# Variance pass of stage two: squares split between ScalarE and a TensorE Gram matrix, with smaller first and last output parts and no GpSimd drain after stage one

A Trainium2 kernel in raw Bass, reviewed for correctness before it was run.

## The reference

~~~python
import numpy as np
import jax
import jax.numpy as jnp
def _softmax(x, axis=-1):
    return jax.nn.softmax(x, axis=axis)
def _gelu(x):
    return jax.nn.gelu(x, approximate=True)
def _silu(x):
    return jax.nn.silu(x)
def _sigmoid(x):
    return jax.nn.sigmoid(x)
def _layernorm(x, axis=-1, eps=1e-05):
    m = jnp.mean(x, axis=axis, keepdims=True)
    v = jnp.var(x, axis=axis, keepdims=True)
    return (x - m) / jnp.sqrt(v + eps)
def _scatter_add(tgt, idx, src, axis=0):
    return tgt.at[idx].add(src)
def _segment_sum(src, seg, n):
    return jax.ops.segment_sum(src, seg, n)
kernel_name = 'mk_gnn_preln_d1_gnn_r64_0878eb'
def setup_inputs(seed: int=0):
    np.random.seed(seed)
    _w = jnp.asarray
    def _rec_inputs():
        import jax
        import jax.numpy as jnp
        _gk = jax.random.key(seed)
        x = -0.000202 + 1 * jax.random.normal(jax.random.fold_in(_gk, 1), (100000, 64), jnp.float32)
        src = jax.random.randint(jax.random.fold_in(_gk, 2), (25000,), 0, 100000, jnp.int32)
        dst = jax.random.randint(jax.random.fold_in(_gk, 3), (25000,), 0, 100000, jnp.int32)
        _o = jnp.argsort(dst, stable=True)
        src = src[_o]
        dst = dst[_o]
        edge_attr_32 = 0.000189758 + 1.00013 * jax.random.normal(jax.random.fold_in(_gk, 11), (25000, 32), jnp.float32)
        return (x, src, dst, edge_attr_32)
    x, src, dst, edge_attr_32 = _rec_inputs()
    def _L0_gnn_setup():
        import jax, jax.numpy as jnp
        import numpy as np
        N_NODES = 100000
        N_EDGES = 25000
        NODE_F = 64
        EDGE_F = 32
        BN_EPS = 1e-05
        key = jax.random.key(seed)
        ks = jax.random.split(key, 8)
        in_dim = 2 * NODE_F + EDGE_F
        scale = 1.0 / np.sqrt(in_dim)
        return {'node_attrs': jax.random.normal(ks[0], (N_NODES, NODE_F), jnp.float32), 'edge_index': jax.random.randint(ks[1], (2, N_EDGES), 0, N_NODES, jnp.int64), 'edge_attrs': jax.random.normal(ks[2], (N_EDGES, EDGE_F), jnp.float32), 'W_f': jax.random.normal(ks[3], (in_dim, NODE_F), jnp.float32) * scale, 'b_f': jnp.zeros((NODE_F,), jnp.float32), 'W_s': jax.random.normal(ks[4], (in_dim, NODE_F), jnp.float32) * scale, 'b_s': jnp.zeros((NODE_F,), jnp.float32), 'gamma': jnp.ones((NODE_F,), jnp.float32), 'beta': jnp.zeros((NODE_F,), jnp.float32)}
    _L0_gnn_all = _L0_gnn_setup()
    _L0_gnn_in = {k: v for k, v in _L0_gnn_all.items() if k in ('W_f', 'b_f', 'W_s', 'b_s', 'gamma', 'beta')}
    del _L0_gnn_all
    return {'x': x, 'src': src, 'dst': dst, 'edge_attr_32': edge_attr_32, 'L0_gnn_W_f': _L0_gnn_in['W_f'], 'L0_gnn_b_f': _L0_gnn_in['b_f'], 'L0_gnn_W_s': _L0_gnn_in['W_s'], 'L0_gnn_b_s': _L0_gnn_in['b_s'], 'L0_gnn_gamma': _L0_gnn_in['gamma'], 'L0_gnn_beta': _L0_gnn_in['beta']}
def reference(x, src, dst, edge_attr_32, L0_gnn_W_f, L0_gnn_b_f, L0_gnn_W_s, L0_gnn_b_s, L0_gnn_gamma, L0_gnn_beta):
    import jax
    import jax.numpy as jnp
    def _L0_gnn_ref(node_attrs, edge_index, edge_attrs, W_f, b_f, W_s, b_s, gamma, beta):
        import jax, jax.numpy as jnp
        import numpy as np
        N_NODES = 100000
        N_EDGES = 25000
        NODE_F = 64
        EDGE_F = 32
        BN_EPS = 1e-05
        source, target = (edge_index[0], edge_index[1])
        x_i = node_attrs[source]
        x_j = node_attrs[target]
        z = jnp.concatenate([x_i, x_j, edge_attrs], axis=-1)
        h = jax.nn.sigmoid(z @ W_f + b_f) * jax.nn.softplus(z @ W_s + b_s)
        message = jax.ops.segment_sum(h, source, num_segments=node_attrs.shape[0])
        mean = jnp.mean(message, axis=0)
        var = jnp.mean((message - mean) ** 2, axis=0)
        normed = (message - mean) * jax.lax.rsqrt(var + BN_EPS) * gamma + beta
        return node_attrs + normed
    edge_index = jnp.stack([src, dst])
    h = jnp.maximum(_layernorm(x, axis=-1), 0.0)
    x = x + _L0_gnn_ref(h, edge_index, edge_attr_32, L0_gnn_W_f, L0_gnn_b_f, L0_gnn_W_s, L0_gnn_b_s, L0_gnn_gamma, L0_gnn_beta)
    return x
_drawn_inputs = setup_inputs
def setup_inputs(seed=0):
    import zlib
    import numpy as np
    out = dict(_drawn_inputs(seed))
    spreads = {'L0_gnn_b_f': (0.0, 0.8),
     'L0_gnn_b_s': (0.0, 0.8),
     'L0_gnn_gamma': (1.0, 0.2),
     'L0_gnn_beta': (0.0, 0.1)}
    factors = {}
    for name, (base, spread) in spreads.items():
        noise = np.random.default_rng([zlib.crc32(name.encode()), seed]).standard_normal(out[name].shape)
        drawn = base * np.exp(spread * noise) if base else spread * noise
        out[name] = jnp.asarray(drawn.astype(out[name].dtype))
    for name, factor in factors.items():
        out[name] = (out[name] * factor).astype(out[name].dtype)
    return out
~~~

## The kernel before

This version passed the check below.

Parts that the change does not touch are left out, as marked.

~~~python
from contextlib import ExitStack
import concourse.bass as bass
from concourse import mybir
F32 = mybir.dt.float32
BF16 = mybir.dt.bfloat16
I32 = mybir.dt.int32
ALU = mybir.AluOpType
ACT = mybir.ActivationFunctionType
AX = mybir.AxisListType
P = 128
NODES, EDGES, F, EF = 100000, 25000, 64, 32
EPS = 1e-5
TILES = 4
GATHERED = 2 * TILES
BULK = 16
ROWS = GATHERED + BULK
E_COLS = EDGES // P
E_REST = EDGES - P * E_COLS
ALL_TILES = E_COLS + 1
GROUPS = ALL_TILES // TILES
LAST = GROUPS - 1
N_ROWS = NODES // P
N_REST = NODES - P * N_ROWS
LAST_ROWS = N_ROWS - BULK * LAST
UNROLL = 6
ITERS = LAST // UNROLL
SKEW = 4
STEPS = GROUPS + SKEW
SLOTS = 3
SPILL = 19
KEPT_ROWS = (GROUPS - SPILL) * BULK
ACC_LAG = 7
ZERO_PARTS = 16
ZERO_AHEAD = 4
DUMP = (TILES + 1) * P
assert ALL_TILES == TILES * GROUPS and ITERS * UNROLL == LAST and UNROLL % SLOTS == 0
assert 0 < LAST_ROWS < BULK
assert (SPILL + 1 + SKEW) % UNROLL == 0
S_BLK = 32
K_BLK = 32
BLOCKS = [(r, min(S_BLK, SPILL * BULK - r)) for r in range(0, SPILL * BULK, S_BLK)]
SPILLED_BLOCKS = len(BLOCKS)
BLOCKS += [(r, min(K_BLK, N_ROWS - r)) for r in range(SPILL * BULK, N_ROWS, K_BLK)]
NB = len(BLOCKS)
M_BUFS = 9
SQ_ROWS = 16
SQ_BUFS = 3
Y_ROWS = 32
BANK_ROWS = 8
SPLIT = 3
class Group:
    def __init__(self, it, off):
        self.it, self.off = it, off
    def back(self, n):
        return Group(self.it, self.off - n)
    @property
    def known(self):
        return isinstance(self.it, int)
    @property
    def n(self):
        return self.it * UNROLL + self.off
    def slot(self, ring):
        return self.off % ring
    def uses(self, ring):
        return self.it * (UNROLL // ring) + self.off // ring
    def exists(self):
        return not self.known or 0 <= self.n < GROUPS
    def nodes(self):
        return not self.known or SKEW <= self.n < STEPS
    @property
    def first_row(self):
        return 0 if self.exists() else GATHERED
    @property
    def end_row(self):
        return ROWS if self.nodes() else GATHERED
def wait_group(eng, sem, g, per=1):
    if not g.known or g.n >= 0:
        eng.wait_ge(sem, per * (g.n + 1) if per > 1 else g.n + 1)
def in_steps(g):
    return not g.known or 0 <= g.n < STEPS
def run_groups(eng, step, extra):
    for u in range(UNROLL):
# ... lines 83 to 88 left out
def build(nc, x, src, dst, ea, w_f, b_f, w_s, b_s, gamma, beta, out, msgs, y_spill):
# ... lines 90 to 93 left out
    with ExitStack() as outer:
        def sem(name):
            return outer.enter_context(nc.semaphore(name))
        def keep(name, shape, dt=F32):
            return outer.enter_context(nc.sbuf_tensor(name, shape, dt))
        y_kept = keep("y_kept", [P, KEPT_ROWS, F])
        ones = keep("ones", [P, P])
        ident = keep("ident", [P, P])
        eps_col = keep("eps_col", [P, 1])
        one_col = keep("one_col", [P, 1])
        msg_sum = keep("msg_sum", [P, F])
        stage_one(nc, sem, x, src, dst, ea, w_f, b_f, w_s, b_s, msgs, y_spill,
                  x_rows, ea_tiles, m_rows, y_kept, ones, ident, eps_col, one_col, msg_sum)
        stage_two(nc, sem, msgs, y_spill, gamma, beta, out, m_rows, out_rows,
                  y_kept, ones, ident, eps_col, msg_sum)
def stage_one(nc, sem, x, src, dst, ea, w_f, b_f, w_s, b_s, msgs, y_spill,
              x_rows, ea_tiles, m_rows, y_kept, ones, ident, eps_col, one_col, msg_sum):
    with ExitStack() as ctx:
        def sb(name, shape, dt=F32):
            return ctx.enter_context(nc.sbuf_tensor(name, shape, dt))
        def ps(name, shape):
            return ctx.enter_context(nc.psum_tensor(name, shape, F32))
# ... lines 116 to 181 left out
        ea_copied = sem("ea_copied")
        z_turned = sem("z_turned")
        z_copied = sem("z_copied")
        v_done = sem("v_done")
        spl_steps = sem("spl_steps")
        spl_done = sem("spl_done")
        soft_done = sem("soft_done")
        gate_done = sem("gate_done")
        msg_done = sem("msg_done")
        src_spread = sem("src_spread")
        same_done = sem("same_done")
        same_steps = sem("same_steps")
        not_later_done = sem("not_later_done")
        later_done = sem("later_done")
        comb_done = sem("comb_done")
        comb_copied = sem("comb_copied")
        gap_done = sem("gap_done")
        moved_done = sem("moved_done")
        target_done = sem("target_done")
        accumulated = sem("accumulated")
        slots_free = sem("slots_free")
        sum_started = sem("sum_started")
        sum_kept = sem("sum_kept")
        X_LAST, EA_LAST = 2, 3
        block = ctx.enter_context(nc.Block())
        @block.sync
        def _(sp):
            for c, v in enumerate((src, dst)):
                sp.dma_start(ids[:, c, 0:E_COLS],
                             v[0:P * E_COLS].rearrange("(p t) -> p t", p=P)).then_inc(ids_loaded, 16)
                sp.dma_start(ids[0:E_REST, c, E_COLS:ALL_TILES],
                             v[P * E_COLS:EDGES].rearrange("(p t) -> p t", t=1)).then_inc(ids_loaded, 16)
                sp.dma_start(ids[E_REST:P, c, E_COLS:ALL_TILES],
                             v[0:P - E_REST].rearrange("(p t) -> p t", t=1)).then_inc(ids_loaded, 16)
            def load_nodes(g):
                slot = g.slot(SLOTS)
                wait_group(sp, y_done, g.back(SLOTS))
                if g.known and g.n == STEPS - 1:
                    sp.dma_start(xg[:, slot, GATHERED:GATHERED + LAST_ROWS, :],
                                 x_rows[:, BULK * LAST:N_ROWS, :]).then_inc(x_loaded[slot], 16)
                    sp.dma_start(xg[0:N_REST, slot, GATHERED + LAST_ROWS, :],
                                 x[P * N_ROWS:NODES, :]).then_inc(x_loaded[slot], 16)
                else:
                    sp.dma_start(xg[:, slot, GATHERED:ROWS, :],
                                 x_rows[:, bass.ds((g.n - SKEW) * BULK, BULK), :]).then_inc(x_loaded[slot], 16)
            def load_edges(g):
                slot = g.slot(SLOTS)
                wait_group(sp, ea_turned, g.back(SLOTS))
                if g.known and g.n == LAST:
                    sp.dma_start(eas[:, slot, 0:TILES - 1, :],
                                 ea_tiles[:, E_COLS - TILES + 1:E_COLS, :]).then_inc(ea_loaded[slot], 16)
                    sp.dma_start(eas[0:E_REST, slot, TILES - 1, :],
                                 ea[P * E_COLS:EDGES, :]).then_inc(ea_loaded[slot], 16)
                    sp.dma_start(eas[E_REST:P, slot, TILES - 1, :],
                                 ea[0:P - E_REST, :]).then_inc(ea_loaded[slot], 16)
                else:
                    sp.dma_start(eas[:, slot, :, :],
                                 ea_tiles[:, bass.ds(g.n * TILES, TILES), :]).then_inc(ea_loaded[slot], 16)
            def load(g):
                if g.nodes():
                    load_nodes(g)
                if g.exists():
                    load_edges(g)
            run_groups(sp, load, SKEW)
        @block.gpsimd
        def _(pool):
            pool.sem_inc(slots_free, UNROLL - 1)
            pool.memset(ident[:, :], 0.0).then_inc(masks_set, 1)
            pool.memset(upto[:, :], 1.0).then_inc(masks_set, 1)
            pool.wait_ge(masks_set, 2)
            pool.affine_select(out=ident[:, :], in_=ident[:, :], compare_op=ALU.not_equal, fill=1.0,
                               base=0, pattern=[[-1, P]], channel_multiplier=1).then_inc(masks_made, 1)
            pool.affine_select(out=upto[:, :], in_=upto[:, :], compare_op=ALU.is_ge, fill=0.0,
                               base=0, pattern=[[-1, P]], channel_multiplier=1).then_inc(masks_made, 1)
            def gather(g):
                slot = g.slot(SLOTS)
                for j in range(TILES):
                    for c in range(2):
                        pool.indirect_dma_start(
                            xg[:, slot, 2 * j + c, :], None, x,
                            bass.IndirectOffsetOnAxis(ap=gidx[:, g.slot(UNROLL), c, j:j + 1], axis=0),
                        ).then_inc(gathered[slot], 16)
            def accumulate(g):
                wait_group(pool, comb_copied, g)
                wait_group(pool, target_done, g)
                wait_group(pool, accumulated, g.back(1), 16 * TILES)
                pool.sem_inc(slots_free, 1)
                for j in range(TILES):
                    pool.indirect_dma_start(
                        msgs, bass.IndirectOffsetOnAxis(ap=target[:, g.slot(UNROLL), j:j + 1], axis=0),
                        comb[:, g.slot(UNROLL), j, :], None, compute_op=ALU.add,
                    ).then_inc(accumulated, 16)
            def step(g):
                if not g.known or g.n < GROUPS:
                    wait_group(pool, staged, g)
                    wait_group(pool, centred, g.back(SLOTS))
                    pool.sem_inc(gathers_begun, 1)
                    gather(g)
                if g.known and g.n == ACC_LAG:
                    pool.wait_ge(table_zeroed, 16 * (ZERO_PARTS + 2))
                if g.back(ACC_LAG).exists():
# ... lines 283 to 292 left out
        def _(dve):
# ... lines 294 to 300 left out
            dve.wait_ge(masks_made, 2)
            dve.tensor_reduce(small[:, 0:1], upto[:, :], AX.X, ALU.add).then_inc(prep, 1)
            dve.wait_ge(prep, 1)
            for j in range(TILES):
# ... lines 305 to 313 left out
            dve.tensor_scalar(src_f[:, E_COLS:ALL_TILES], small[:, 3:4], small[:, 1:2], small[:, 2:3],
                              ALU.mult, ALU.add).then_inc(prep, 1)
            dve.wait_ge(prep, 4)
            dve.tensor_copy(own[:, 0, :], src_f[:, 0:TILES]).then_inc(own_staged, 1)
# ... lines 318 to 323 left out
            def sums(g):
# ... lines 325 to 327 left out
                if g.nodes():
                    extra = 16 * (X_LAST - 1) if g.known and g.n == STEPS - 1 else 0
                    dve.wait_ge(x_loaded[slot], 16 * (g.uses(SLOTS) - len(range(slot, SKEW, SLOTS))) + 16 + extra)
                wait_group(dve, centred, g.back(1))
                dve.tensor_reduce(row_sum[:, rows], xg[:, slot, rows, :], AX.X, ALU.add).then_inc(summed, 1)
            def centre(g):
                wait_group(dve, summed, g)
# ... lines 335 to 343 left out
            def sum_squares(g):
                wait_group(dve, squared, g)
                wait_group(dve, lnv_done, g.back(1))
                rows = slice(g.first_row, g.end_row)
                dve.tensor_reduce(row_ssq[:, rows], sq[:, rows, :], AX.X, ALU.add).then_inc(ssq_done, 1)
            def count_not_later(g):
                wait_group(dve, src_spread, g)
                wait_group(dve, later_done, g.back(1))
                for b in range(TILES):
                    ins = dve.scalar_tensor_tensor(
                        out=not_later[:, b, :], in0=ps_src[:, b, :], scalar=own[:, g.slot(UNROLL), b:b + 1],
                        in1=upto[:, :], op0=ALU.is_equal, op1=ALU.mult, accum_out=no_later[:, b:b + 1])
                ins.then_inc(not_later_done, 1)
            def targets(g):
                rows = own[:, g.slot(UNROLL), :]
# ... lines 359 to 361 left out
                wait_group(dve, moved_done, g.back(1))
                dve.tensor_tensor(gap[:, :], dump_row[:, :], rows, ALU.subtract).then_inc(gap_done, 1)
                wait_group(dve, later_done, g)
                wait_group(dve, gap_done, g)
                wait_group(dve, target_done, g.back(1))
                dve.scalar_tensor_tensor(out=moved[:, :], in0=later[:, :], scalar=0.5, in1=gap[:, :],
                                         op0=ALU.is_gt, op1=ALU.mult).then_inc(moved_done, 1)
                wait_group(dve, moved_done, g)
                wait_group(dve, slots_free, g)
                dve.tensor_tensor(target[:, g.slot(UNROLL), :], moved[:, :], rows, ALU.add).then_inc(target_done, 1)
            def softplus(g):
                wait_group(dve, spl_done, g)
                wait_group(dve, msg_done, g.back(1))
                wait_group(dve, gate_done, g.back(1))
                dve.scalar_tensor_tensor(out=soft[:, :, :], in0=ps_v[g.slot(2)][:, :, :], scalar=0.0, in1=spl[:, :, :],
                                         op0=ALU.max, op1=ALU.add).then_inc(soft_done, 1)
            def normalise(g):
                wait_group(dve, rstd_done, g)
                rows = slice(g.first_row, g.end_row)
                h = xc[:, g.slot(2), rows, :]
                dve.scalar_tensor_tensor(out=h, in0=h, scalar=0.0,
                                         in1=row_rstd[:, rows].unsqueeze(2)
                                         .to_broadcast([P, g.end_row - g.first_row, F]),
                                         op0=ALU.max, op1=ALU.mult).then_inc(h_done, 1)
            def residual(g, spill):
                if not g.nodes():
# ... lines 388 to 393 left out
                dve.tensor_tensor(y_kept[:, bass.ds(row, BULK), :], xc[:, g.slot(2), GATHERED:ROWS, :],
                                  xg[:, g.slot(SLOTS), GATHERED:ROWS, :], ALU.add).then_inc(y_done, 1)
            def message(g):
                wait_group(dve, gate_done, g)
                wait_group(dve, comb_done, g.back(1))
                dve.tensor_tensor(msg[:, :, :], gate[:, :, :], soft[:, :, F:2 * F], ALU.mult).then_inc(msg_done, 1)
            def step(g, spill):
                if g.back(3).exists():
# ... lines 402 to 420 left out
            dve.tensor_scalar(w_e[:, :, 0:F], w_e[:, :, 0:F], -1.0, None, ALU.mult)
            dve.tensor_scalar(b_row[:, :, 0:F], b_row[:, :, 0:F], -1.0, None, ALU.mult).then_inc(prep, 1)
            for u in range(1, UNROLL):
                step(Group(0, u), True)
# ... lines 425 to 434 left out
        def _(act):
# ... lines 436 to 451 left out
            def square(g):
                wait_group(act, centred, g)
                wait_group(act, ssq_done, g.back(1))
                rows = slice(g.first_row, g.end_row)
                act.activation(sq[:, rows, :], xc[:, g.slot(2), rows, :], ACT.Square).then_inc(squared, 1)
            def rstd(g):
                wait_group(act, ssq_done, g)
# ... lines 459 to 463 left out
                wait_group(act, h_done, g.back(1))
                act.activation(row_rstd[:, rows], row_lnv[:, rows], ACT.Exp, scale=-0.5).then_inc(rstd_done, 1)
            def gates(g):
                wait_group(act, soft_done, g)
# ... lines 468 to 483 left out
            def same_source(g):
                wait_group(act, src_spread, g)
                wait_group(act, comb_done, g.back(1))
                for b in range(TILES):
                    ins = act.activation(same[:, b, b:TILES, :], ps_src[:, b:TILES, :], ACT.Abs, scale=-1.0,
                                         bias=own[:, g.slot(UNROLL), b:b + 1])
                ins.then_inc(same_steps, 1)
                wait_group(act, same_steps, g)
                wait_group(act, later_done, g.back(1))
                for b in range(TILES):
                    ins = act.activation(same[:, b, b:TILES, :], same[:, b, b:TILES, :], ACT.Relu, scale=-1.0,
                                         bias=one_col[:, 0:1], accum_out=matches[:, b:b + 1])
                ins.then_inc(same_done, 1)
            def copy_comb(g):
                wait_group(act, comb_done, g)
# ... lines 499 to 546 left out
            act.wait_ge(spilled, 16 * SPILL)
        @block.tensor
        def _(pe):
            pe.wait_ge(masks_made, 2)
            pe.wait_ge(consts, 1)
            pe.wait_ge(prep, 5)
            pe.matmul(ps_sum[:, :], zeros[:, 0:P], zeros[:, 0:F], start=True, stop=True,
                      skip_group_check=True).then_inc(sum_started, 1)
            def turn_edges(g):
                extra = 16 * (EA_LAST - 1) if g.known and g.n == LAST else 0
                pe.wait_ge(ea_loaded[g.slot(SLOTS)], 16 * g.uses(SLOTS) + 16 + extra)
                wait_group(pe, ea_copied, g.back(1))
                pe.transpose(ps_e[:, :], eas[:, g.slot(SLOTS), :, :].rearrange("p t f -> p (t f)"),
                             ident[:, :]).then_inc(ea_turned, 1)
            def spread_sources(g):
                wait_group(pe, same_done, g.back(1))
                wait_group(pe, not_later_done, g.back(1))
                wait_group(pe, own_staged, g)
                for j in range(TILES):
                    ins = pe.matmul(ps_src[:, j, :], own[:, g.slot(UNROLL), j:j + 1].to_broadcast([P, P]),
                                    ident[:, :], start=True, stop=True)
                ins.then_inc(src_spread, 1)
            def turn_z(g):
                wait_group(pe, h_done, g)
                wait_group(pe, z_copied, g.back(1))
                for j in range(TILES):
                    ins = pe.transpose(ps_z[:, j, :],
                                       xc[:, g.slot(2), 2 * j:2 * j + 2, :].rearrange("p c f -> p (c f)"),
                                       ident[:, :])
                ins.then_inc(z_turned, 1)
            def products(g):
                wait_group(pe, soft_done, g.back(2))
                v = ps_v[g.slot(2)]
                wait_group(pe, ea_copied, g)
                wait_group(pe, z_copied, g)
                pe.matmul(v[:, :, :].rearrange("p t f -> p (t f)"), ones[0:1, :],
                          b_row[0:1, :, :].rearrange("p t f -> p (t f)"), start=True, stop=True)
                for j in range(TILES):
                    pe.matmul(v[:, j, :], ea_t[:, :], w_e[:, j, :], start=False, stop=True,
                              skip_group_check=True)
                    ins = pe.matmul(v[:, j, :], z_t[:, j, :], w_z[:, :], start=False, stop=True,
                                    skip_group_check=True)
                ins.then_inc(v_done, 1)
            def combine(g):
                wait_group(pe, same_done, g)
                wait_group(pe, msg_done, g)
                wait_group(pe, comb_copied, g.back(1))
                for j in range(TILES):
                    for b in range(j + 1):
                        pe.matmul(ps_c[:, j, :], same[:, b, j, :], msg[:, b, :], start=(b == 0), stop=(b == j))
                last = g.known and g.n == LAST
                for j in range(TILES):
                    w = real if last and j == TILES - 1 else ones
                    ins = pe.matmul(ps_sum[:, :], w[:, :], msg[:, j, :], start=False, stop=True, skip_group_check=True)
                ins.then_inc(comb_done, 1)
            def step(g):
                if g.back(3).exists():
# ... lines 604 to 606 left out
                    turn_z(g.back(1))
                    products(g.back(1))
                    spread_sources(g.back(1))
            run_groups(pe, step, 3)
def stage_two(nc, sem, msgs, y_spill, gamma, beta, out, m_rows, out_rows, y_kept, ones, ident, eps_col, msg_sum):
    with ExitStack() as ctx:
        def sb(name, shape, dt=F32):
            return ctx.enter_context(nc.sbuf_tensor(name, shape, dt))
        m_buf = sb("m_buf", [P, M_BUFS, max(n for _, n in BLOCKS), F])
        m_rest = sb("m_rest", [N_REST, F])
        sq_acc = sb("sq_acc", [P, SQ_ROWS, F])
        sq_row = sb("sq_row", [P, F])
        gam = sb("gam", [P, F])
        bet = sb("bet", [P, F])
        mean = sb("mean", [P, F])
        mean2 = sb("mean2", [P, F])
        var = sb("var", [P, F])
        lnv = sb("lnv", [P, F])
        scale = sb("scale", [P, F])
        shift = sb("shift", [P, F])
        part = sb("part", [P, SPLIT, F], BF16)
        left = sb("left", [P, SPLIT, F])
        shift_row = sb("shift_row", [P, F], BF16)
        ones_b = sb("ones_b", [SPLIT, P], BF16)
        ps_all = ctx.enter_context(nc.psum_tensor("ps_all", [P, 2 * Y_ROWS, F], F32))
        ps_sq = [ps_all[:, i * SQ_ROWS:(i + 1) * SQ_ROWS, :] for i in range(SQ_BUFS)]
        ps_tot = ps_all[:, SQ_BUFS * SQ_ROWS, :]
        ps_y = [ps_all[:, i * Y_ROWS:(i + 1) * Y_ROWS, :] for i in range(2)]
        m_loaded = [sem(f"m_loaded{i}") for i in range(M_BUFS)]
        rest_loaded = sem("rest_loaded")
        affine_loaded = sem("affine_loaded")
        y_loaded = [sem(f"y_loaded{i}") for i in range(SPILLED_BLOCKS)]
        block_squared = sem("block_squared")
        part_squared = sem("part_squared")
        part_cleared = sem("part_cleared")
        part_added = sem("part_added")
        acc_reduced = sem("acc_reduced")
        total_ready = sem("total_ready")
        var_ready = sem("var_ready")
        ln_ready = sem("ln_ready")
        rstd_ready = sem("rstd_ready")
        chain = sem("chain")
        shift_ready = sem("shift_ready")
        split_done = sem("split_done")
        scaled = sem("scaled")
        y_summed = sem("y_summed")
        added = sem("added")
        rest_done = sem("rest_done")
        stored = [sem(f"stored{i}") for i in range(M_BUFS)]
        rest_stored = sem("rest_stored")
        parts = [(b, r, min(SQ_ROWS, n - r)) for b, (_, n) in enumerate(BLOCKS) for r in range(0, n, SQ_ROWS)]
        REST = -1
        parts.insert(parts.index((M_BUFS, 0, SQ_ROWS)), (REST, 0, 1))
        def rows_of(part, data):
            b, _, n = part
            return data[0:N_REST, 0:1, :] if b == REST else data[:, 0:n, :]
        held = list(range(NB - M_BUFS, NB))
        order = held + list(range(SPILLED_BLOCKS, NB - M_BUFS)) + list(range(SPILLED_BLOCKS))
        assert len(order) == NB
        rest_row = (LAST - SPILL) * BULK + LAST_ROWS
        def buf_of(i):
            return order[i] % M_BUFS if i < M_BUFS else order[i % M_BUFS] % M_BUFS
        def loads_of(i):
            b = buf_of(i)
            return len([k for k in range(NB) if k % M_BUFS == b]) + len(
                [k for k in range(M_BUFS, i + 1) if buf_of(k) == b])
        def stores_of(i):
            return len([k for k, _, _ in y_parts if k <= i and buf_of(k) == buf_of(i)])
        def y_of(b):
            r0, n = BLOCKS[b]
            if b >= SPILLED_BLOCKS:
                return y_kept[:, r0 - SPILL * BULK:r0 - SPILL * BULK + n, :]
            return y_kept[:, b * S_BLK:b * S_BLK + n, :]
        takes = {}
        for b in range(SPILLED_BLOCKS):
            lo, hi = b * S_BLK, b * S_BLK + BLOCKS[b][1]
            over = [i for i, k in enumerate(order) if k >= SPILLED_BLOCKS
                    and BLOCKS[k][0] - SPILL * BULK < hi and BLOCKS[k][0] - SPILL * BULK + BLOCKS[k][1] > lo]
            takes[b] = max(over)
        def part_rows(i):
            return Y_ROWS // 2 if i in (0, 1, NB - 1) else Y_ROWS
        y_parts = [(i, r, min(part_rows(i), BLOCKS[b][1] - r)) for i, b in enumerate(order)
                   for r in range(0, BLOCKS[b][1], part_rows(i))]
        def sums_of(i):
            return len([k for k, _, _ in y_parts if k <= i])
        block = ctx.enter_context(nc.Block())
        @block.sync
        def _(sp):
            for b, (r0, n) in enumerate(BLOCKS):
                if b == M_BUFS:
                    sp.dma_start(m_rest[:, :], msgs[P * N_ROWS:NODES, :]).then_inc(rest_loaded, 16)
                    for to, row in ((gam, gamma), (bet, beta)):
                        sp.dma_start(to[:, :], row.rearrange("(a f) -> a f", a=1).to_broadcast([P, F])
                                     ).then_inc(affine_loaded, 16)
                if b >= M_BUFS:
                    sp.wait_ge(block_squared, b - M_BUFS + 1)
                sp.dma_start(m_buf[:, b % M_BUFS, 0:n, :], m_rows[:, r0:r0 + n, :]).then_inc(m_loaded[b % M_BUFS], 16)
            for i in range(M_BUFS, NB):
                b = order[i]
                r0, n = BLOCKS[b]
                if b < SPILLED_BLOCKS:
                    sp.wait_ge(y_summed, sums_of(takes[b]))
                    sp.dma_start(y_of(b), y_spill[:, r0:r0 + n, :]).then_inc(y_loaded[b], 16)
                sp.wait_ge(stored[buf_of(i)], 16 * stores_of(i - M_BUFS))
                sp.dma_start(m_buf[:, buf_of(i), 0:n, :], m_rows[:, r0:r0 + n, :]).then_inc(m_loaded[buf_of(i)], 16)
        @block.scalar
        def _(act):
            for k, (b, r, n) in enumerate(parts):
                if k >= SQ_BUFS:
                    act.wait_ge(part_added, k - SQ_BUFS + 1)
                if b == REST:
                    act.wait_ge(rest_loaded, 16)
                    act.activation(ps_sq[k % SQ_BUFS][0:N_REST, 0, :], m_rest[:, :], ACT.Square
                                   ).then_inc(part_squared, 1)
                    continue
                if r == 0:
                    act.wait_ge(m_loaded[b % M_BUFS], 16 * (b // M_BUFS + 1))
                ins = act.activation(ps_sq[k % SQ_BUFS][:, 0:n, :], m_buf[:, b % M_BUFS, r:r + n, :], ACT.Square)
                ins.then_inc(part_squared, 1)
                if r + n == BLOCKS[b][1]:
                    act.wait_ge(part_squared, k + 1)
                    act.sem_inc(block_squared, 1)
            act.wait_ge(var_ready, 1)
            act.activation(lnv[:, :], var[:, :], ACT.Ln, bias=eps_col[:, 0:1]).then_inc(ln_ready, 1)
            act.wait_ge(ln_ready, 1)
            act.activation(var[:, :], lnv[:, :], ACT.Exp, scale=-0.5).then_inc(rstd_ready, 1)
            for k, (i, r, n) in enumerate(y_parts):
                r0 = BLOCKS[order[i]][0] + r
                act.wait_ge(added, k + 1)
                act.dma_start(out_rows[:, r0:r0 + n, :], m_buf[:, buf_of(i), r:r + n, :]).then_inc(stored[buf_of(i)], 16)
            act.wait_ge(rest_done, 3)
            act.dma_start(out[P * N_ROWS:NODES, :], m_rest[:, :]).then_inc(rest_stored, 16)
            for k in range(M_BUFS):
                last = max(i for i in range(NB) if buf_of(i) == k)
                act.wait_ge(stored[k], 16 * stores_of(last))
            act.wait_ge(rest_stored, 16)
        @block.tensor
        def _(pe):
            pe.wait_ge(acc_reduced, 1)
            pe.matmul(ps_tot, ones[:, :], sq_row[:, :], start=True, stop=True).then_inc(total_ready, 1)
            def add_rows(k):
                i, r, n = y_parts[k]
                for c in range(0, n, BANK_ROWS):
                    w = min(BANK_ROWS, n - c)
                    pe.matmul(ps_y[k % 2][:, c:c + w, :], ident[:, :], y_of(order[i])[:, r + c:r + c + w, :],
                              start=True, stop=False, skip_group_check=True)
            def add_shift(k):
                _, _, n = y_parts[k]
                for c in range(0, n, BANK_ROWS):
                    w = min(BANK_ROWS, n - c)
                    ins = pe.matmul(ps_y[k % 2][:, c:c + w, :], ones_b[:, :],
                                    shift_row[0:SPLIT, :].unsqueeze(1).to_broadcast([SPLIT, w, F]),
                                    start=False, stop=True, skip_group_check=True)
                ins.then_inc(y_summed, 1)
            pe.wait_ge(var_ready, 1)
            add_rows(0)
            pe.wait_ge(split_done, SPLIT)
            add_shift(0)
            add_rows(1)
            add_shift(1)
            for k in range(2, len(y_parts)):
                b = order[y_parts[k][0]]
                if b < SPILLED_BLOCKS:
                    pe.wait_ge(y_loaded[b], 16)
                pe.wait_ge(added, k - 1)
                add_rows(k)
                add_shift(k)
        @block.vector
        def _(dve):
            dve.memset(ones_b[:, :], 1.0)
            dve.memset(sq_acc[:, :, :], 0.0).then_inc(part_cleared, 1)
            dve.wait_ge(part_cleared, 1)
            for k, part_k in enumerate(parts):
                dve.wait_ge(part_squared, k + 1)
                if k:
                    dve.wait_ge(part_added, k)
                total = rows_of(part_k, sq_acc)
                dve.tensor_tensor(total, total, rows_of(part_k, ps_sq[k % SQ_BUFS]), ALU.add).then_inc(part_added, 1)
            dve.wait_ge(part_added, len(parts))
            dve.tensor_reduce(sq_row[:, :], sq_acc[:, :, :].rearrange("p r f -> p f r"), AX.X,
                              ALU.add).then_inc(acc_reduced, 1)
            dve.tensor_scalar(mean[:, :], msg_sum[:, :], 1.0 / NODES, None, ALU.mult).then_inc(chain, 1)
            dve.wait_ge(chain, 1)
            dve.tensor_tensor(mean2[:, :], mean[:, :], mean[:, :], ALU.mult).then_inc(chain, 1)
            dve.wait_ge(chain, 2)
            dve.wait_ge(total_ready, 1)
            dve.scalar_tensor_tensor(out=var[:, :], in0=ps_tot, scalar=1.0 / NODES, in1=mean2[:, :],
                                     op0=ALU.mult, op1=ALU.subtract).then_inc(var_ready, 1)
            dve.wait_ge(rstd_ready, 1)
            dve.wait_ge(affine_loaded, 32)
            dve.tensor_tensor(scale[:, :], var[:, :], gam[:, :], ALU.mult).then_inc(chain, 1)
            dve.wait_ge(chain, 3)
            dve.tensor_tensor(mean2[:, :], mean[:, :], scale[:, :], ALU.mult).then_inc(chain, 1)
            dve.wait_ge(chain, 4)
            dve.tensor_tensor(shift[:, :], bet[:, :], mean2[:, :], ALU.subtract).then_inc(shift_ready, 1)
            dve.wait_ge(shift_ready, 1)
            for k in range(SPLIT):
                dve.tensor_copy(part[:, k, :], shift[:, :] if k == 0 else left[:, k, :]).then_inc(chain, 1)
                dve.wait_ge(chain, 5 + 2 * k)
                if k < SPLIT - 1:
                    dve.tensor_tensor(left[:, k + 1, :], shift[:, :] if k == 0 else left[:, k, :], part[:, k, :],
                                      ALU.subtract).then_inc(chain, 1)
                    dve.wait_ge(chain, 6 + 2 * k)
            for k in range(SPLIT):
                if k == 0:
                    ins = dve.tensor_scalar(shift_row[:, :], part[:, k, :], ident[:, k:k + 1], None, ALU.mult)
                else:
                    ins = dve.scalar_tensor_tensor(out=shift_row[:, :], in0=part[:, k, :], scalar=ident[:, k:k + 1],
                                                   in1=shift_row[:, :], op0=ALU.mult, op1=ALU.add)
                ins.then_inc(split_done, 1)
                dve.wait_ge(split_done, k + 1)
            for k, (i, r, n) in enumerate(y_parts):
                m = m_buf[:, buf_of(i), r:r + n, :]
                dve.wait_ge(m_loaded[buf_of(i)], 16 * loads_of(i))
                dve.tensor_tensor(m, m, scale[:, :].unsqueeze(1).to_broadcast([P, n, F]), ALU.mult).then_inc(scaled, 1)
                dve.wait_ge(scaled, k + 1)
                dve.wait_ge(y_summed, k + 1)
                dve.tensor_tensor(m, m, ps_y[k % 2][:, 0:n, :], ALU.add).then_inc(added, 1)
            dve.tensor_tensor(m_rest[:, :], m_rest[:, :], scale[0:N_REST, :], ALU.mult).then_inc(rest_done, 1)
            dve.wait_ge(rest_done, 1)
            dve.tensor_tensor(m_rest[:, :], m_rest[:, :], y_kept[0:N_REST, rest_row, :], ALU.add).then_inc(rest_done, 1)
            dve.wait_ge(rest_done, 2)
            dve.tensor_tensor(m_rest[:, :], m_rest[:, :], shift[0:N_REST, :], ALU.add).then_inc(rest_done, 1)
_INS = ["x", "src", "dst", "edge_attr_32", "L0_gnn_W_f", "L0_gnn_b_f", "L0_gnn_W_s", "L0_gnn_b_s",
        "L0_gnn_gamma", "L0_gnn_beta"]
def kernel(**inputs):
    import numpy as _np
    import concourse.bacc as _bacc
    from concourse.bass_utils import run_bass_kernel_spmd as _run
    nc = _bacc.Bacc("TRN2", target_bir_lowering=False, num_devices=1)
    arrays, args = {}, []
    for name in _INS:
        a = _np.ascontiguousarray(inputs[name])
        arrays[f"in_{name}_dram"] = a
        args.append(nc.dram_tensor(f"in_{name}_dram", a.shape, mybir.dt.from_np(a.dtype), kind="ExternalInput").ap())
    out = nc.dram_tensor("out_dram", (NODES, F), F32, kind="ExternalOutput").ap()
    msgs = nc.dram_tensor("msgs_dram", (NODES + DUMP, F), F32, kind="Internal").ap()
    y_spill = nc.dram_tensor("y_spill_dram", (P, SPILL * BULK, F), F32, kind="Internal").ap()
    build(nc, *args, out, msgs, y_spill)
    r = _run(nc, [arrays], core_ids=[0])
    return r.results[0]["out_dram"]
~~~

## The change

The sum of squares over all message rows was bound by ScalarE squaring into PSUM and VectorE adding. The change leaves up to 20 rows of each block on that path and gives the rest to TensorE, which accumulates a 128x128 Gram matrix of row pairs. The diagonal of that matrix is masked with `ident` and folded into `ps_tot` by two matmuls against `ones`. Finer output parts at both ends of the y pass and a stage-one block without a GpSimd drain are meant to shorten the start and the tail.

~~~diff
--- before.py
+++ after.py
@@ -42,10 +42,11 @@
 SPILLED_BLOCKS = len(BLOCKS)
 BLOCKS += [(r, min(K_BLK, N_ROWS - r)) for r in range(SPILL * BULK, N_ROWS, K_BLK)]
 NB = len(BLOCKS)
 M_BUFS = 9
-SQ_ROWS = 16
-SQ_BUFS = 3
+SQ_ROWS = 20
+SQ_BUFS = 2
+SQ_SPAN = 24
 Y_ROWS = 32
 BANK_ROWS = 8
 SPLIT = 3
 class Group:
@@ -202,9 +203,9 @@
         slots_free = sem("slots_free")
         sum_started = sem("sum_started")
         sum_kept = sem("sum_kept")
         X_LAST, EA_LAST = 2, 3
-        block = ctx.enter_context(nc.Block())
+        block = ctx.enter_context(nc.Block(no_gpsimd_drain=True))
         @block.sync
         def _(sp):
             for c, v in enumerate((src, dst)):
                 sp.dma_start(ids[:, c, 0:E_COLS],
@@ -627,21 +628,25 @@
         part = sb("part", [P, SPLIT, F], BF16)
         left = sb("left", [P, SPLIT, F])
         shift_row = sb("shift_row", [P, F], BF16)
         ones_b = sb("ones_b", [SPLIT, P], BF16)
+        gram_diag = sb("gram_diag", [P, 2, F])
         ps_all = ctx.enter_context(nc.psum_tensor("ps_all", [P, 2 * Y_ROWS, F], F32))
-        ps_sq = [ps_all[:, i * SQ_ROWS:(i + 1) * SQ_ROWS, :] for i in range(SQ_BUFS)]
-        ps_tot = ps_all[:, SQ_BUFS * SQ_ROWS, :]
+        ps_sq = [ps_all[:, i * SQ_SPAN:i * SQ_SPAN + SQ_ROWS, :] for i in range(SQ_BUFS)]
+        ps_tot = ps_all[:, SQ_BUFS * SQ_SPAN, :]
+        ps_gram = ps_all[:, SQ_BUFS * SQ_SPAN + BANK_ROWS:SQ_BUFS * SQ_SPAN + BANK_ROWS + 2, :].rearrange(
+            "p r f -> p (r f)")
         ps_y = [ps_all[:, i * Y_ROWS:(i + 1) * Y_ROWS, :] for i in range(2)]
         m_loaded = [sem(f"m_loaded{i}") for i in range(M_BUFS)]
         rest_loaded = sem("rest_loaded")
         affine_loaded = sem("affine_loaded")
         y_loaded = [sem(f"y_loaded{i}") for i in range(SPILLED_BLOCKS)]
         block_squared = sem("block_squared")
-        part_squared = sem("part_squared")
-        part_cleared = sem("part_cleared")
-        part_added = sem("part_added")
+        acc_cleared = sem("acc_cleared")
+        block_added = sem("block_added")
         acc_reduced = sem("acc_reduced")
+        block_crossed = sem("block_crossed")
+        diag_taken = sem("diag_taken")
         total_ready = sem("total_ready")
         var_ready = sem("var_ready")
         ln_ready = sem("ln_ready")
         rstd_ready = sem("rstd_ready")
@@ -653,14 +658,11 @@
         added = sem("added")
         rest_done = sem("rest_done")
         stored = [sem(f"stored{i}") for i in range(M_BUFS)]
         rest_stored = sem("rest_stored")
-        parts = [(b, r, min(SQ_ROWS, n - r)) for b, (_, n) in enumerate(BLOCKS) for r in range(0, n, SQ_ROWS)]
-        REST = -1
-        parts.insert(parts.index((M_BUFS, 0, SQ_ROWS)), (REST, 0, 1))
-        def rows_of(part, data):
-            b, _, n = part
-            return data[0:N_REST, 0:1, :] if b == REST else data[:, 0:n, :]
+        def squared_rows(b):
+            n = BLOCKS[b][1]
+            return BANK_ROWS if b == NB - 1 else min(SQ_ROWS, n)
         held = list(range(NB - M_BUFS, NB))
         order = held + list(range(SPILLED_BLOCKS, NB - M_BUFS)) + list(range(SPILLED_BLOCKS))
         assert len(order) == NB
         rest_row = (LAST - SPILL) * BULK + LAST_ROWS
@@ -683,9 +685,9 @@
             over = [i for i, k in enumerate(order) if k >= SPILLED_BLOCKS
                     and BLOCKS[k][0] - SPILL * BULK < hi and BLOCKS[k][0] - SPILL * BULK + BLOCKS[k][1] > lo]
             takes[b] = max(over)
         def part_rows(i):
-            return Y_ROWS // 2 if i in (0, 1, NB - 1) else Y_ROWS
+            return {0: BANK_ROWS, 1: Y_ROWS // 2, NB - 2: BANK_ROWS, NB - 1: BANK_ROWS}.get(i, Y_ROWS)
         y_parts = [(i, r, min(part_rows(i), BLOCKS[b][1] - r)) for i, b in enumerate(order)
                    for r in range(0, BLOCKS[b][1], part_rows(i))]
         def sums_of(i):
             return len([k for k, _, _ in y_parts if k <= i])
@@ -699,8 +701,9 @@
                         sp.dma_start(to[:, :], row.rearrange("(a f) -> a f", a=1).to_broadcast([P, F])
                                      ).then_inc(affine_loaded, 16)
                 if b >= M_BUFS:
                     sp.wait_ge(block_squared, b - M_BUFS + 1)
+                    sp.wait_ge(block_crossed, b - M_BUFS + 1)
                 sp.dma_start(m_buf[:, b % M_BUFS, 0:n, :], m_rows[:, r0:r0 + n, :]).then_inc(m_loaded[b % M_BUFS], 16)
             for i in range(M_BUFS, NB):
                 b = order[i]
                 r0, n = BLOCKS[b]
@@ -710,23 +713,15 @@
                 sp.wait_ge(stored[buf_of(i)], 16 * stores_of(i - M_BUFS))
                 sp.dma_start(m_buf[:, buf_of(i), 0:n, :], m_rows[:, r0:r0 + n, :]).then_inc(m_loaded[buf_of(i)], 16)
         @block.scalar
         def _(act):
-            for k, (b, r, n) in enumerate(parts):
-                if k >= SQ_BUFS:
-                    act.wait_ge(part_added, k - SQ_BUFS + 1)
-                if b == REST:
-                    act.wait_ge(rest_loaded, 16)
-                    act.activation(ps_sq[k % SQ_BUFS][0:N_REST, 0, :], m_rest[:, :], ACT.Square
-                                   ).then_inc(part_squared, 1)
-                    continue
-                if r == 0:
-                    act.wait_ge(m_loaded[b % M_BUFS], 16 * (b // M_BUFS + 1))
-                ins = act.activation(ps_sq[k % SQ_BUFS][:, 0:n, :], m_buf[:, b % M_BUFS, r:r + n, :], ACT.Square)
-                ins.then_inc(part_squared, 1)
-                if r + n == BLOCKS[b][1]:
-                    act.wait_ge(part_squared, k + 1)
-                    act.sem_inc(block_squared, 1)
+            for b in range(NB):
+                n = squared_rows(b)
+                if b >= SQ_BUFS:
+                    act.wait_ge(block_added, b - SQ_BUFS + 1)
+                act.wait_ge(m_loaded[b % M_BUFS], 16 * (b // M_BUFS + 1))
+                act.activation(ps_sq[b % SQ_BUFS][:, 0:n, :], m_buf[:, b % M_BUFS, 0:n, :], ACT.Square
+                               ).then_inc(block_squared, 1)
             act.wait_ge(var_ready, 1)
             act.activation(lnv[:, :], var[:, :], ACT.Ln, bias=eps_col[:, 0:1]).then_inc(ln_ready, 1)
             act.wait_ge(ln_ready, 1)
             act.activation(var[:, :], lnv[:, :], ACT.Exp, scale=-0.5).then_inc(rstd_ready, 1)
@@ -741,10 +736,25 @@
                 act.wait_ge(stored[k], 16 * stores_of(last))
             act.wait_ge(rest_stored, 16)
         @block.tensor
         def _(pe):
-            pe.wait_ge(acc_reduced, 1)
-            pe.matmul(ps_tot, ones[:, :], sq_row[:, :], start=True, stop=True).then_inc(total_ready, 1)
+            def cross(rows, w, start):
+                return pe.matmul(ps_gram[0:w, 0:w], rows, rows, start=start, stop=True, skip_group_check=True)
+            for b in range(NB):
+                pe.wait_ge(m_loaded[b % M_BUFS], 16 * (b // M_BUFS + 1))
+                n = BLOCKS[b][1]
+                ins = None
+                for r in range(squared_rows(b), n, 2):
+                    w = min(2, n - r)
+                    ins = cross(m_buf[:, b % M_BUFS, r:r + w, :].rearrange("p r f -> p (r f)"), w * F,
+                                b == 0 and r == squared_rows(0))
+                if ins is None:
+                    pe.sem_inc(block_crossed, 1)
+                else:
+                    ins.then_inc(block_crossed, 1)
+                if b == M_BUFS:
+                    pe.wait_ge(rest_loaded, 16)
+                    cross(m_rest[:, :], F, False)
             def add_rows(k):
                 i, r, n = y_parts[k]
                 for c in range(0, n, BANK_ROWS):
                     w = min(BANK_ROWS, n - c)
@@ -757,9 +767,14 @@
                     ins = pe.matmul(ps_y[k % 2][:, c:c + w, :], ones_b[:, :],
                                     shift_row[0:SPLIT, :].unsqueeze(1).to_broadcast([SPLIT, w, F]),
                                     start=False, stop=True, skip_group_check=True)
                 ins.then_inc(y_summed, 1)
-            pe.wait_ge(var_ready, 1)
+            pe.wait_ge(acc_reduced, 1)
+            pe.matmul(ps_tot, ones[:, :], sq_row[:, :], start=True, stop=False)
+            pe.wait_ge(diag_taken, 1)
+            for c in range(2):
+                ins = pe.matmul(ps_tot, ones[:, :], gram_diag[:, c, :], start=False, stop=(c == 1))
+            ins.then_inc(total_ready, 1)
             add_rows(0)
             pe.wait_ge(split_done, SPLIT)
             add_shift(0)
             add_rows(1)
@@ -773,22 +788,26 @@
                 add_shift(k)
         @block.vector
         def _(dve):
             dve.memset(ones_b[:, :], 1.0)
-            dve.memset(sq_acc[:, :, :], 0.0).then_inc(part_cleared, 1)
-            dve.wait_ge(part_cleared, 1)
-            for k, part_k in enumerate(parts):
-                dve.wait_ge(part_squared, k + 1)
-                if k:
-                    dve.wait_ge(part_added, k)
-                total = rows_of(part_k, sq_acc)
-                dve.tensor_tensor(total, total, rows_of(part_k, ps_sq[k % SQ_BUFS]), ALU.add).then_inc(part_added, 1)
-            dve.wait_ge(part_added, len(parts))
-            dve.tensor_reduce(sq_row[:, :], sq_acc[:, :, :].rearrange("p r f -> p f r"), AX.X,
-                              ALU.add).then_inc(acc_reduced, 1)
+            dve.memset(sq_acc[:, :, :], 0.0).then_inc(acc_cleared, 1)
             dve.tensor_scalar(mean[:, :], msg_sum[:, :], 1.0 / NODES, None, ALU.mult).then_inc(chain, 1)
             dve.wait_ge(chain, 1)
             dve.tensor_tensor(mean2[:, :], mean[:, :], mean[:, :], ALU.mult).then_inc(chain, 1)
+            dve.wait_ge(acc_cleared, 1)
+            for b in range(NB):
+                n = squared_rows(b)
+                dve.wait_ge(block_squared, b + 1)
+                if b:
+                    dve.wait_ge(block_added, b)
+                dve.tensor_tensor(sq_acc[:, 0:n, :], sq_acc[:, 0:n, :], ps_sq[b % SQ_BUFS][:, 0:n, :],
+                                  ALU.add).then_inc(block_added, 1)
+            dve.wait_ge(block_added, NB)
+            dve.tensor_reduce(sq_row[:, :], sq_acc[:, :, :].rearrange("p r f -> p f r"), AX.X,
+                              ALU.add).then_inc(acc_reduced, 1)
+            dve.wait_ge(block_crossed, NB)
+            dve.tensor_tensor(gram_diag[:, :, :].rearrange("p r f -> p (r f)"), ps_gram, ident[:, :],
+                              ALU.mult).then_inc(diag_taken, 1)
             dve.wait_ge(chain, 2)
             dve.wait_ge(total_ready, 1)
             dve.scalar_tensor_tensor(out=var[:, :], in0=ps_tot, scalar=1.0 / NODES, in1=mean2[:, :],
                                      op0=ALU.mult, op1=ALU.subtract).then_inc(var_ready, 1)
~~~

## The check

The check is the build for the chip, then a run in the instruction-level simulator with its race detector on. The run must end, and the outputs must be finite and agree with the reference within bounds. The ways it can end:

A. it passes
B. a data race: two accesses to the same memory (SBUF, PSUM or DRAM) that nothing orders, a PSUM bank conflict among them
C. a semaphore race: a wait that different increments can meet, or an increment or clear that is not ordered with a wait and can change what the wait sees
D. deadlock or hang: instructions wait on each other for ever, whether the build finds the cycle, the simulator stops, or the run times out
E. NaN or inf turns up in an output or on the way
F. wrong values: finite, but they differ from the reference by more than the check allows
G. a read of memory that was never written or still holds another tile's data, or an access out of bounds
H. the build refuses the kernel: no space, an operand or instruction that the hardware rules do not allow, or a check of the builder such as low-precision accumulation
I. the chip stops the program with an error

## The review, before the run

**Sizes.** `NB` is 25. Block 9 has 16 rows, block 24 has 29, and the others have 32. `squared_rows` gives 20, except 16 for block 9 and 8 for block 24.

**PSUM.** One bank holds 8 rows.
- `ps_sq` takes banks 0-2 and 3-5, `ps_tot` bank 6 and `ps_gram` bank 7. TensorE's `ps_tot` and `ps_gram` are therefore in separate banks from the `ps_sq` that ScalarE writes and VectorE reads.
- `block_added` orders the reuse of `ps_sq`.
- `add_rows(0)` writes bank 0 only after `acc_reduced`, when every `ps_sq` read is over.
- `add_rows(1)` writes bank 4 after `split_done`, which follows the read of `ps_tot`.

**Gram accumulation.** Only the first matmul (`b == 0 and r == squared_rows(0)`) has start set, and it covers all 128x128, so later adds meet set bits. Block 24 ends in a single row with a 64x64 output. The 32 rest rows also use 64x64. VectorE reads after `block_crossed` reaches 25, and 24 matmul increments plus one `sem_inc` make 25.

**Diagonal.** `gram_diag[p, c, f]` keeps p = 64c + f. The two `ones` matmuls add both halves to `ps_tot`. The algebra is right, and everything read has been written.

**`m_buf` reuse.** This is the doubtful place. `sp` refills a buffer after `block_squared` and `block_crossed` both reach `b - M_BUFS + 1`. `block_squared` is now incremented by the activations themselves, in order.

`block_crossed` has two kinds of increment. Most come from `ins.then_inc(block_crossed, 1)` on the last matmul of a block. For block 9, `range(16, 16, 2)` is empty, so `pe.sem_inc(block_crossed, 1)` runs instead. Just before it, TensorE waits only for `m_loaded[0]` to reach 32. That load depends on block 0 being finished and says nothing about block 8.

The Trainium skill's PSUM page says a sequencer-only semaphore operation waits for earlier matmuls to be dispatched, not completed. The bare increment can therefore land while block 8's last matmul is in flight. The count is then 8 + 1 = 9 without block 8.

`sp` waits for exactly 9 before loading block 17 into buffer 17 % 9 = 8, which is block 8's buffer. Two different increments can meet that wait, and one of them allows an overwrite of rows that TensorE is still reading. In practice the DMA for block 9 probably arrives late enough, but no semaphore orders the two.

The old ScalarE code waited on `part_squared` before its own `act.sem_inc(block_squared, 1)`. The new TensorE path has no such wait. The outcome turns on whether the detector treats a TensorE `sem_inc` as ordered after matmul completion.

**Rest matmul.** It carries no increment, but block 10's matmul follows it on the same engine, and matmuls complete in order.

**y parts.** Block 16 splits into four parts of 8, block 17 into two of 16, block 8 into four of 8, and block 9 into two of 8. `sums_of`, `stores_of` and the PE wait on `added` all derive from `y_parts`, so the counts follow.

**Deadlock.** `sp` first needs block 0 squared and crossed, and both depend only on the initial loads. TensorE needs `acc_reduced` and then `diag_taken`, which VectorE produces in that order. No cycle appears.

**Space.** `sq_acc` grows by 1 KiB and `gram_diag` adds 512 bytes. The total is near 203 KiB per partition, below the roughly 208 KiB usable.

**Stage-one drain.** The Pool masks are waited for through `masks_made`. The final wait for the accumulating DMAs lies in unshown lines. A drain is not the usual proof of DMA completion, so this is a smaller risk.

**Numerics.** The products stay fp32 and the sum of squares is the same quantity in another order.

**Least trusted place:** `pe.sem_inc(block_crossed, 1)`.

Chances: A 34%, B 9%, C 47%, D 2%, E 1%, F 2%, G 1%, H 3%, I 1%.

Forecast: C

## The result

The version failed with a semaphore race.

~~~text
SemaphoreRace: PE (I-4277) increments semaphore 179:block_crossed from 9 to 10 and is not ordered after SP (I-3959)'s wait for it >= 2, which can be met by PE (I-4226) (incremented it to 2) and also by this update: on hardware the wait may pass after either.
~~~

## The repair

A later version passed the same check. Against the failing version:

~~~diff
--- before.py
+++ after.py
@@ -655,19 +655,19 @@
         split_done = sem("split_done")
         scaled = sem("scaled")
         y_summed = sem("y_summed")
         added = sem("added")
         rest_done = sem("rest_done")
         stored = [sem(f"stored{i}") for i in range(M_BUFS)]
         rest_stored = sem("rest_stored")
         def squared_rows(b):
             n = BLOCKS[b][1]
-            return BANK_ROWS if b == NB - 1 else min(SQ_ROWS, n)
+            return BANK_ROWS if b == NB - 1 else n * SQ_ROWS // S_BLK
         held = list(range(NB - M_BUFS, NB))
         order = held + list(range(SPILLED_BLOCKS, NB - M_BUFS)) + list(range(SPILLED_BLOCKS))
         assert len(order) == NB
         rest_row = (LAST - SPILL) * BULK + LAST_ROWS
         def buf_of(i):
             return order[i] % M_BUFS if i < M_BUFS else order[i % M_BUFS] % M_BUFS
         def loads_of(i):
             b = buf_of(i)
             return len([k for k in range(NB) if k % M_BUFS == b]) + len(
@@ -736,27 +736,23 @@
                 act.wait_ge(stored[k], 16 * stores_of(last))
             act.wait_ge(rest_stored, 16)
         @block.tensor
         def _(pe):
             def cross(rows, w, start):
                 return pe.matmul(ps_gram[0:w, 0:w], rows, rows, start=start, stop=True, skip_group_check=True)
             for b in range(NB):
                 pe.wait_ge(m_loaded[b % M_BUFS], 16 * (b // M_BUFS + 1))
                 n = BLOCKS[b][1]
-                ins = None
                 for r in range(squared_rows(b), n, 2):
                     w = min(2, n - r)
                     ins = cross(m_buf[:, b % M_BUFS, r:r + w, :].rearrange("p r f -> p (r f)"), w * F,
                                 b == 0 and r == squared_rows(0))
-                if ins is None:
-                    pe.sem_inc(block_crossed, 1)
-                else:
-                    ins.then_inc(block_crossed, 1)
+                ins.then_inc(block_crossed, 1)
                 if b == M_BUFS:
                     pe.wait_ge(rest_loaded, 16)
                     cross(m_rest[:, :], F, False)
             def add_rows(k):
                 i, r, n = y_parts[k]
                 for c in range(0, n, BANK_ROWS):
                     w = min(BANK_ROWS, n - c)
                     pe.matmul(ps_y[k % 2][:, c:c + w, :], ident[:, :], y_of(order[i])[:, r + c:r + c + w, :],
                               start=True, stop=False, skip_group_check=True)
~~~

## Which parts matter

Each of these was run through the same check:

- only the part of the repair at lines 664 to 664 (from `return BANK_ROWS if b == NB - 1 else min(SQ_ROWS, n)`) of the failing version: passed the check
- only the part of the repair at lines 745 to 745 (from `ins = None`) of the failing version: was refused by the build ("AssertionError: I-4275: 2 semaphore updates (block_crossed, block_crossed) on one instruction; bass accepts 1. The compiler would reject block_crossed. Put block_crossed on a later instruction. /   line 863, in kernel: build(nc, *args, out, msgs, y_spill) /   line 108, in build: stage_two(nc, sem, msgs, y_spill, gamma, beta, out, m_rows, out_rows,")

## Why

**The fault.** It lies in the TensorE loop of stage two, where one semaphore gets two kinds of increment:

- `ins.then_inc(block_crossed, 1)` rides on the last matmul of a block and fires when that matmul completes.
- `pe.sem_inc(block_crossed, 1)` rides on no matmul. It runs for a block that gives TensorE no rows.

Only block 9 takes the second path. It has 16 rows, `min(SQ_ROWS, n)` is 16, and `range(16, 16, 2)` is empty, so `ins` stays `None`.

**The instructions.** The tool says I-4226 raised the count to 2, so it is the last matmul of block 1. Blocks 2 to 8 each add one wait and six matmuls, and 7 × 7 = 49. Block 8's last matmul is therefore I-4275, block 9's `m_loaded` wait is I-4276, and the bare increment is I-4277, as reported ("from 9 to 10").

**What orders I-4277.** Apart from TensorE's earlier waits for the initial loads, its one guard is the wait for `m_loaded[0]` to reach 32, the load of block 9. `sp` issues that load after waiting for `block_crossed` >= 1. So I-4277 follows block 0's increment and nothing later from the matmuls of blocks 1 to 8.

`sp`'s next wait on `block_crossed`, before it loads block 10, is for >= 2 (10 - 9 + 1). It comes after the load of block 9 was issued, so I-4277 is not ordered after it. Block 0's increment plus I-4277 already make 2 while block 1's matmuls may still be running. `sp` could then load block 10 into buffer 10 % 9 = 1, which those matmuls read. That is the report: the wait can be met by I-4226 or by I-4277.

By the same arithmetic the waits for 3 to 9 are open too; the message names only the one for 2. Increments that ride on matmuls raise no such question, because matmuls complete in program order: the third cannot arrive without the second.

**The repair.** The line `n * SQ_ROWS // S_BLK` does the work. A block of 32 rows still gives ScalarE 20, but block 9 now gives it 10, leaving rows 10 to 15 as three matmuls. Every block then ends on a matmul and the bare increment is never reached. The run with this line alone passed. It is a cure: a count of n now means that blocks 0 to n - 1 have been read by TensorE.

The other lines are cleanup. Removing `ins = None` alone was refused by the build with two updates of `block_crossed` on I-4275. In block 9, `ins` still named block 8's last matmul, which already carried its increment. So that cleanup needs block 9 to have a matmul of its own, which the first line gives it.

Keeping the 16-row split and adding `pe.wait_ge(block_crossed, b)` before the bare increment should also order it, as the old ScalarE code did with `part_squared`. Not run.

The drain option, the new `part_rows` and the Gram diagonal are unchanged in the passing version and play no part.

**Not settled.** No run shows an actual overwrite or a wrong output, nor whether the tool would also report the later waits.

## On a chip

It could do harm on a chip: the Trainium skill's PSUM page says that a semaphore operation run on the sequencer waits only for earlier matmuls to be dispatched, so the count can rise early and `sp` can overwrite rows still being read, which would give a wrong Gram matrix and variance with no error. Whether the time taken to load block 9 always hides this is shown by nothing here; the code does not enforce it.

## The review in hindsight

The review was right, and the deciding step was separating the two kinds of increment on `block_crossed`. It found that block 9 reaches `pe.sem_inc(block_crossed, 1)`, noted that the only guard is `m_loaded[0]` at 32, and set this against the old code's wait before its own bare increment. Its count of 24 plus 1 was also correct, and it did not take that total as proof of order.

It has one flaw. It wrote that the load "says nothing about block 8" and worked out only the wait for 9, with block 17 and buffer 8. The load says nothing about any of blocks 1 to 8. The earliest exposed wait is for 2, before block 10 goes into buffer 1, and that is the one the tool named. Starting from what the load of block 9 does guarantee, a count of 1, would have led there.

## What to carry to other kernels

When a semaphore counts completions of engine instructions, look for any increment of it that rides on no such instruction, for example in a branch for an empty trip. Such an increment can run ahead of work already dispatched, so a correct total does not show what each value means. Ask which increments are guaranteed to have landed before the bare one, and check every wait above that count. Giving every trip real work to carry the increment cured it here.
